# A change to a kernel

A Trainium2 kernel in raw Bass. Each change is traced through the code before it is run; then its result is given, and at the end why.

## The inputs

From the reference program:

~~~python
kernel_name = 'mk_adaln_ffn_d1_seqx_r4_6805c0'
~~~

The reference program's inputs, by name, type and shape:

~~~text
x: float32 [128, 64, 1024]
itok_B_78_3631: int32 [128]
L0_cond_log_dt: float32 [64]
L0_cond_C: float32 [64, 64, 2]
L0_cond_log_A_real: float32 [64, 64]
L0_cond_A_imag: float32 [64, 64]
L0_cond_D: float32 [64]
L0_ffn_router_weight: float32 [64, 1024]
L0_ffn_router_bias: float32 [64]
L0_ffn_expert_bias: float32 [64, 1024]
~~~

## The kernel

This version passes the check below. Parts that the changes do not touch are left out, as marked.

~~~python
from contextlib import ExitStack
import numpy as np
import concourse.bass as bass
from concourse import mybir
F32 = mybir.dt.float32
F32R = mybir.dt.float32r
I32 = mybir.dt.int32
ALU = mybir.AluOpType
ACT = mybir.ActivationFunctionType
P = 128
B, H, L = 128, 64, 1024
N, E, TOP = 64, 64, 8
NC = L // P
HALF = NC // 2
G = H // 2
UNROLL = 4
HB = 2 * UNROLL
NI, NA = 64, L // 64
NJ = NI + 2 * NA
ROW = P + L
ROUND = 1.5 * 2.0 ** 23
# ... lines 22 to 27 left out
def inverse_two_pi_parts():
    x = 1.0 / (2.0 * np.pi)
    c1 = np.round(x * 2 ** 14) / 2 ** 14
    c2 = np.round((x - c1) * 2 ** 26) / 2 ** 26
    return float(c1), float(c2), float(x - c1 - c2)
def build(nc, x, x_rev, lens, modes, d_skip, router, router_bias, expert_bias, steps, offsets, l_index,
          identity, out):
    ctx = ExitStack()
    with ctx:
        def sb(name, shape, dt=F32):
            return ctx.enter_context(nc.sbuf_tensor(name, shape, dt))
        def ps(name, shape):
# ... lines 40 to 54 stand in the diff
        len_f = sb("len_f", [P, B])
        l_idx = sb("l_idx", [P, NC])
        rwt = sb("rwt", [P, NC, E])
        rbias = sb("rbias", [P, 1])
        ebt = sb("ebt", [P, L])
        ebt_hi = sb("ebt_hi", [P, L], F32R)
        ebt_lo = sb("ebt_lo", [P, L], F32R)
# ... lines 62 to 68 stand in the diff
        escore = sb("escore", [P, 2, E])
        esum = sb("esum", [P, 2])
        rsum = sb("rsum", [P, 2])
        dropped = sb("dropped", [P, 2, E])
        kept = sb("kept", [P, 2, E])
        weight2 = sb("weight2", [P, 2, 2, E])
        weight_t = sb("weight_t", [P, 2 * B], F32R)
        md = sb("md", [P, 5, H])
        dsk = sb("dsk", [1, H])
        st = sb("st", [P, NJ])
        off = sb("off", [P, NJ])
        cx = sb("cx", [P, 24, H])
        qx = sb("qx", [P, 6, H])
        cb_hi = sb("cb_hi", [P, H], F32R)
        ci = sb("ci", [P, 2, H], I32)
        turn_hi = sb("turn_hi", [P, H])
        turn_lo = sb("turn_lo", [P, H])
        decay = sb("decay", [P, H])
        coef_own = sb("coef_own", [P, H])
        coef_oth = sb("coef_oth", [P, H])
        ph = sb("ph", [P, HB, NJ])
        ph_int = sb("ph_int", [P, HB, NJ])
        ph_lo = sb("ph_lo", [P, HB, NJ])
        dec = sb("dec", [P, HB, NI + NA])
        sn = sb("sn", [P, HB, NJ])
        ex = sb("ex", [P, HB, NI + NA])
        w_own = sb("w_own", [P, HB, NA])
# ... lines 96 to 103 stand in the diff
        bias_p = ps("bias_p", [P, 2, 2, 2 * B])
        logit_p = bank_t[:, 0:256]
        weight_p = bank_t[:, 256:512]
# ... lines 107 to 117 stand in the diff
        steps_loaded = sem("steps_loaded")
        consts_loaded = sem("consts_loaded")
        zeros_made = sem("zeros_made")
        pad_written = sem("pad_written")
        filter_written = sem("filter_written")
        const_step = sem("const_step")
        const_hi = sem("const_hi")
        mask_ready = sem("mask_ready")
# ... lines 126 to 129 left out
        head_dve = sem("head_dve")
        head_act = sem("head_act")
        tab_pool = sem("tab_pool")
        tab_dve = sem("tab_dve")
# ... lines 134 to 142 stand in the diff
        z_half = sem("z_half")
# ... lines 144 to 150 stand in the diff
        drop_done = sem("drop_done")
        kept_step = sem("kept_step")
# ... lines 153 to 156 left out
        expert_hi_ready = sem("expert_hi_ready")
        expert_lo_ready = sem("expert_lo_ready")
# ... lines 159 to 161 left out
        mixed = sem("mixed")
        final = sem("final")
        last_final = sem("last_final")
        block = ctx.enter_context(nc.Block())
        def run(eng, group, last):
            for g in range(UNROLL):
                group(g, 0, g)
            with eng.Fori(1, G // UNROLL - 1, 1) as it:
                for k in range(UNROLL):
                    group(it * UNROLL + k, it, k)
            for g in range(G - UNROLL, last):
                group(g, g // UNROLL, g % UNROLL)
        def bias_in(g, half):
            if isinstance(g, int) and g >= G - 2 and half == 1:
                return y[g % 2][:, :, :].rearrange("p (t q j) b -> p t q (j b)", t=2, q=2)
            return bias_p[:, :, :, :]
        def there(g):
            return 0 <= g < G if isinstance(g, int) else True
# ... lines 180 to 188 stand in the diff
            sp.dma_start(rwt[:, :, :], router).then_inc(consts_loaded, 16)
            sp.dma_start(rbias[:, :], router_bias).then_inc(consts_loaded, 16)
            sp.dma_start(ebt[:, :], expert_bias).then_inc(consts_loaded, 16)
            sp.dma_start(ident[:, :], identity).then_inc(consts_loaded, 16)
            sp.dma_start(us[1][:, :, :, :], x_rev[1]).then_inc(u_loaded[1], 16)
# ... lines 194 to 242 stand in the diff
            nc.gpsimd.memset(ones[:, :].bitcast(F32), 1.0).then_inc(zeros_made, 1)
            def tables(nb, c0=0, c1=HB, done=tab_pool):
                n = c1 - c0
                hs = slice(c0, c1) if isinstance(nb, int) and nb == 0 else bass.ts(nb, HB)
                if not (isinstance(nb, int) and nb == 0):
                    pool.wait_ge(tab_dve, 10 * nb)
                def along_steps(a, width=NJ):
                    return a[:, hs].unsqueeze(2).broadcast_to([P, n, width])
                def for_channels(a, width=NJ):
                    return a[:, 0:width].unsqueeze(1).broadcast_to([P, n, width])
                nc.gpsimd.tensor_tensor(ph[:, c0:c1, :], along_steps(turn_hi), for_channels(st), ALU.mult)\
                  .then_inc(done, 1)
                nc.gpsimd.tensor_tensor(ph_lo[:, c0:c1, :], along_steps(turn_lo), for_channels(st), ALU.mult)\
                  .then_inc(done, 1)
                pool.wait_ge(done, 4 * nb + 1)
                nc.gpsimd.tensor_tensor(ph[:, c0:c1, :], ph[:, c0:c1, :], for_channels(off), ALU.add)\
# ... lines 259 to 274 stand in the diff
                nc.gpsimd.tensor_tensor(o, a, b, op).then_inc(quotient_step, 1)
            pool.wait_ge(modes_loaded, 16)
# ... lines 277 to 284 left out
            step(5, q[2], q[2], q[3], ALU.subtract)
            step(6, q[4], c_im, are, ALU.mult)
            step(7, q[5], c_re, aim, ALU.mult)
            step(8, q[4], q[4], q[5], ALU.add)
# ... lines 289 to 311 stand in the diff
                act.wait_ge(u_loaded[k % 2], 32 * it + 16 * (k // 2) + 16)
                if not (isinstance(g, int) and g < 2):
                    act.wait_ge(conv_half, 4 * g - 4)
# ... lines 315 to 336 stand in the diff
            act.wait_ge(const_hi, 3)
            nc.scalar.activation(cx[:, 10, :], cx[:, 9, :], ACT.Sin, scale=TWO_PI).then_inc(const_hi, 1)
            nc.scalar.activation(cx[:, 11, :], cx[:, 9, :], ACT.Sin, scale=TWO_PI / 2).then_inc(const_hi, 1)
            act.wait_ge(head_pool, 4)
            nc.scalar.activation(ex[:, 0:2, :], dec[:, 0:2, :], ACT.Exp).then_inc(head_act, 1)
# ... lines 342 to 381 stand in the diff
                        ins = nc.scalar.activation(escore[:, j, :], token[:, j, :], ACT.Exp,
                                                   bias=neg_max[:, j:j + 1], accum_out=esum[:, j:j + 1])
# ... lines 384 to 389 stand in the diff
            steps_done = [0]
            def link(ins, behind=0):
                steps_done[0] += 1
                ins.then_inc(const_step, 1)
# ... lines 394 to 396 left out
            def ts(o, a, s1, s2, op0, op1, behind=0):
                link(nc.vector.tensor_scalar(o, a, s1, s2, op0, op1), behind)
            def stt(o, a, s, b, op0, op1, behind=0):
                link(nc.vector.scalar_tensor_tensor(o, a, s, b, op0, op1), behind)
            steady = (tab_pool, tab_dve, tab_act)
            head = (head_pool, head_dve, head_act)
            def reduce_phases(nb, c0, c1, from_pool, done, from_act, steps):
                t, whole, low = (a[:, c0:c1, :] for a in (ph, ph_int, ph_lo))
                for n in steps:
                    if n == 0:
                        dve.wait_ge(from_pool, 4 * nb + 3)
                    else:
                        dve.wait_ge(done, 10 * nb + n)
                    if n in (0, 3):
                        ins = nc.vector.tensor_scalar(whole, t, ROUND, ROUND, ALU.add, ALU.subtract)
                    elif n in (1, 4):
                        ins = nc.vector.tensor_tensor(t, t, whole, ALU.subtract)
                    else:
                        ins = nc.vector.tensor_tensor(t, t, low, ALU.add)
                    ins.then_inc(done, 1)
            def make_tables(nb, c0, c1, from_pool, done, from_act):
                n = c1 - c0
                hs = slice(c0, c1) if isinstance(nb, int) and nb == 0 else bass.ts(nb, HB)
                dve.wait_ge(from_act, 2 * nb + 2)
                if not (isinstance(nb, int) and nb == 0):
                    dve.wait_ge(filter_mm, UNROLL * nb)
                nc.vector.tensor_tensor(tab_v[:, c0:c1, :], sn[:, c0:c1, 0:NI], ex[:, c0:c1, 0:NI], ALU.mult)\
                  .then_inc(done, 1)
                nc.vector.tensor_tensor(w_own[:, c0:c1, :], sn[:, c0:c1, NI:NI + NA],
                                        coef_own[:, hs].unsqueeze(2).broadcast_to([P, n, NA]), ALU.mult)\
                  .then_inc(done, 1)
                nc.vector.tensor_tensor(w_oth[:, c0:c1, :], sn[:, c0:c1, NI + NA:NJ],
                                        coef_oth[:, hs].unsqueeze(2).broadcast_to([P, n, NA]), ALU.mult)\
                  .then_inc(done, 1)
                dve.wait_ge(done, 10 * nb + 8)
                nc.vector.tensor_tensor(w_own[:, c0:c1, :], w_own[:, c0:c1, :], w_oth[:, c0:c1, :], ALU.add)\
                  .then_inc(done, 1)
                dve.wait_ge(done, 10 * nb + 9)
# ... lines 435 to 460 left out
            dve.sem_inc(exps_ready, 1)
            tt(c[0], aim, dt, ALU.mult)
            dve.sem_inc(const_hi, 1)
            stt(decay[:, :], are, -1.0, dt, ALU.mult, ALU.mult)
            c1, c2, c3 = inverse_two_pi_parts()
# ... lines 466 to 482 left out
            ts(c[5], bh, c2, None, ALU.mult, ALU.bypass)
            tt(c[3], c[3], c[5], ALU.add, behind=1)
            stt(q, q, EXP_SERIES[2], rest, ALU.add, ALU.mult, behind=1)
            ts(turn_hi[:, :], c[3], ROUND18, ROUND18, ALU.add, ALU.subtract, behind=1)
            stt(q, q, EXP_SERIES[3], rest, ALU.add, ALU.mult, behind=1)
            tt(c[2], c[2], turn_hi[:, :], ALU.subtract, behind=1)
# ... lines 489 to 497 left out
            dve.sem_inc(turns_ready, 1)
            tt(c[8], turn_hi[:, :], turn_lo[:, :], ALU.add, behind=1)
            stt(c[18], two_k, -1.0, c[18], ALU.add, ALU.add, behind=1)
            ts(c[7], c[8], ROUND, ROUND, ALU.add, ALU.subtract)
            tt(c[9], c[8], c[7], ALU.subtract)
            dve.sem_inc(const_hi, 1)
# ... lines 504 to 507 left out
            reduce_phases(0, 0, 2, *head, steps=(0,))
# ... lines 509 to 511 left out
            reduce_phases(0, 0, 2, *head, steps=(1,))
            tt(c[20], c[19], c[17], ALU.mult, behind=1)
            reduce_phases(0, 0, 2, *head, steps=(2,))
            tt(c[5], c[6], c[21], ALU.mult, behind=1)
            reduce_phases(0, 0, 2, *head, steps=(3,))
            tt(c[20], c[20], c[18], ALU.add, behind=1)
            reduce_phases(0, 0, 2, *head, steps=(4,))
# ... lines 519 to 521 left out
            tt(coef_own[0:N, :], cx[0:N, 3, :], cx[0:N, 5, :], ALU.add, behind=1)
            stt(coef_own[N:P, :], cx[N:P, 3, :], -1.0, cx[N:P, 5, :], ALU.mult, ALU.subtract, behind=1)
# ... lines 524 to 531 stand in the diff
                                        u_hi[k % 2][:, :, :, :].bitcast(F32), ALU.subtract)\
                  .then_inc(u_lo_ready, 1)
# ... lines 534 to 550 stand in the diff
                nc.vector.tensor_scalar(neg_max[:, :], top8[:, :, 0], -1.0, None, ALU.mult, ALU.bypass)\
                  .then_inc(max_step, 1)
                for j in range(2):
# ... lines 554 to 559 stand in the diff
                nc.vector.scalar_tensor_tensor(kept[:, :, :], dropped[:, :, :], LOWEST, escore[:, :, :],
                                               ALU.is_equal, ALU.mult).then_inc(kept_step, 1)
                dve.wait_ge(kept_step, 2 * g + 2)
                if not (isinstance(g, int) and g == 0):
                    dve.wait_ge(weight_mm, g)
                nc.vector.tensor_tensor(weight2[:, :, :, :], kept[:, :, :].unsqueeze(2).broadcast_to([P, 2, 2, E]),
                                        rsum[:, :].unsqueeze(2).unsqueeze(3).broadcast_to([P, 2, 2, E]), ALU.mult)\
                  .then_inc(weights_ready, 1)
            def low_weights(g):
                dve.wait_ge(weight_hi_ready, g + 1)
                nc.vector.tensor_tensor(weight_t[E:P, :], weight_p[E:P, :], weight_t[E:P, :].bitcast(F32),
                                        ALU.subtract).then_inc(weight_t_ready, 1)
            def scale(g, k, half):
                dve.wait_ge(wsum_mm, g + 1)
                zv = zs[k % 4][:, half * HALF:(half + 1) * HALF, :, :].rearrange("p c j b -> p c (j b)")
                nc.vector.tensor_tensor(zv, zv, wsum_p.unsqueeze(1).broadcast_to([P, HALF, 2 * B]), ALU.mult)\
                  .then_inc(scaled, 1)
            def mix(g, k, half):
                cs = slice(half * HALF, (half + 1) * HALF)
                dve.wait_ge(scaled, 2 * g + half + 1)
                dve.wait_ge(bias_mm, 2 * g + half + 1)
                zv = zs[k % 4][:, cs, :, :].rearrange("p (q t) j b -> p q t (j b)", t=2)
                nc.vector.tensor_tensor(zv, zv, bias_in(g, half).rearrange("p t q n -> p q t n"), ALU.add)\
# ... lines 583 to 657 stand in the diff
        def _(pe):
            def filters_of(g, it, k):
                if isinstance(g, int) and g == 0:
                    pe.wait_ge(head_dve, 10)
                else:
                    pe.wait_ge(tab_dve, 10 * (it + k // UNROLL) + 10)
                    pe.wait_ge(k_copied, g)
                if not (isinstance(g, int) and g < 4):
                    pe.wait_ge(scaled, 2 * g - 6)
                for j in range(2):
                    hb = 2 * (k % UNROLL) + j
                    ins = nc.tensor.matmul(filter_p[:, j * NI:(j + 1) * NI], tab_w[:, hb, :], tab_v[:, hb, :],
                                           start=True, stop=True)
# ... lines 671 to 696 stand in the diff
                        ins = nc.tensor.matmul(logit_p[odd * E:(odd + 1) * E, :], rwt[:, 2 * q + odd, :],
                                               zs[k % 4][:, 2 * q + odd, :, :], start=(q == 0),
                                               stop=(q == NC // 2 - 1))
                ins.then_inc(logits_mm, 1)
            def tokens(g):
                pe.wait_ge(logit_t_ready, g + 1)
                for j in range(2):
                    ins = nc.tensor.transpose(token_p[:, j * P:(j + 1) * P], logit_t[:, j * B:(j + 1) * B],
                                              ident[:, :])
                ins.then_inc(token_mm, 1)
            def weights(g):
                pe.wait_ge(weights_ready, g + 1)
                if not (isinstance(g, int) and g == 0):
                    pe.wait_ge(weight_t_ready, g)
                for j in range(2):
                    ins = nc.tensor.transpose(weight_p[:, j * B:(j + 1) * B],
                                              weight2[:, j, :, :].rearrange("p t e -> p (t e)"), ident[:, :])
                ins.then_inc(weight_mm, 1)
            def weight_sums(g):
                if not (isinstance(g, int) and g == 0):
                    pe.wait_ge(scaled, 2 * g)
                pe.wait_ge(k_copied, min(g + 4, G) if isinstance(g, int) else g + 4)
                pe.wait_ge(weight_t_ready, g + 1)
                nc.tensor.matmul(wsum_p, ones[:, :], weight_t[:, :], start=True, stop=True)\
                  .then_inc(wsum_mm, 1)
            def bias(g, half):
                if isinstance(g, int) and g == 0 and half == 0:
                    pe.wait_ge(expert_lo_ready, 1)
                if isinstance(g, int) and g >= G - 2 and half == 1:
                    pe.wait_ge(z_half, 4 * G)
                elif not (isinstance(g, int) and g == 0 and half == 0):
                    pe.wait_ge(mixed, 2 * g + half)
                for q in range(2):
                    for odd in range(2):
                        cols = bass.ts(4 * half + 2 * q + odd, P)
                        nc.tensor.matmul(bias_in(g, half)[:, odd, q, :], ebt_hi[:, cols], weight_t[:, :],
                                         start=True, stop=False)
                        ins = nc.tensor.matmul(bias_in(g, half)[:, odd, q, :], ebt_lo[:, cols], weight_t[:, :],
# ... lines 735 to 750 stand in the diff
                    tokens(g - 1)
                if there(g - 2):
                    bias(g - 2, 1)
                convolve(g, it, k, 1, 0)
                if there(g + 2):
                    filters_of(g + 2, it, k + 2)
                convolve(g, it, k, 1, 1)
# ... lines 758 to 767 stand in the diff
            bias(G - 1, 0)
            bias(G - 1, 1)
def kernel(x, itok_B_78_3631, L0_cond_log_dt, L0_cond_C, L0_cond_log_A_real, L0_cond_A_imag, L0_cond_D,
# ... lines 771 to 780 left out
    modes = np.stack([np.broadcast_to(log_dt, (P, H)), twice(log_a), twice(a_im), twice(c_in[:, :, 0]),
                      twice(c_in[:, :, 1])], axis=1)
    steps = np.concatenate([np.arange(NI), NI * np.arange(NA), NI * np.arange(NA)])
    cosine_first = np.repeat([0.25, 0.0], N)[:, None]
    offsets = np.concatenate([np.broadcast_to(cosine_first, (P, NI + NA)),
                              np.broadcast_to(0.25 - cosine_first, (P, NA))], axis=1)
    by_group = x.reshape(B, G, 2, NC, P).transpose(1, 4, 3, 2, 0)
    sent = {
        "x": by_group.reshape(G, P, 2 * L),
        "x_rev": by_group[:, ::-1].reshape(G, P, 2 * L),
        "lens": np.broadcast_to(length, (P, B)),
        "modes": modes,
        "d_skip": d.reshape(1, H),
        "router": rw.reshape(E, NC, P).transpose(2, 1, 0),
        "router_bias": np.concatenate([rb, np.zeros(E, rb.dtype)]).reshape(P, 1),
        "expert_bias": np.concatenate([eb, eb], axis=0),
        "steps": np.broadcast_to(steps, (P, NJ)).astype(f32),
        "offsets": offsets.astype(f32),
        "l_index": (np.arange(P)[:, None] + P * np.arange(NC)[None, :]).astype(f32),
# ... lines 800 to 803 left out
    aps = {name: nc.dram_tensor(f"in_{name}", a.shape, mybir.dt.from_np(a.dtype), kind="ExternalInput").ap()
           for name, a in sent.items()}
    out = nc.dram_tensor("out_dram", (G, P, 2 * L), F32, kind="ExternalOutput").ap()
# ... lines 807 to 810 left out
~~~

## The check

Each version is built for the chip and then run in the instruction-level simulator with its race detector on. The run must end, and the outputs must be finite and agree with the reference within bounds. A version can fail by a data race, a semaphore race, a deadlock, NaN or inf, wrong values, a read of memory that it has not written, or a refusal by the build. The simulator fills memory that was never written with NaN and refuses most reads of bytes that still belong to an earlier tile.

## Change 1, to the kernel above

~~~diff
--- before.py
+++ after.py
@@ -40,15 +40,12 @@
             return ctx.enter_context(nc.psum_tensor(name, shape, F32))
         def sem(name):
             return ctx.enter_context(nc.semaphore(name))
-        filters = nc.dram_tensor("filters", [H, ROW], F32, kind="Internal").ap()
-        toeplitz = bass.AP(filters.tensor, filters.offset + 1, [[ROW, H], [1, P], [1, L]])
-        xs = [sb(f"xs{i}", [P, NC, 2, B]) for i in range(2)]
+        filters = nc.dram_tensor("filters", [H * 2, ROW], F32, kind="Internal").ap()
+        toeplitz = bass.AP(filters.tensor, filters.offset + 1, [[2 * ROW, H], [1, P], [ROW, 2], [1, L]])
         us = [sb(f"us{i}", [P, NC, 2, B]) for i in range(2)]
         u_hi = [sb(f"u_hi{i}", [P, NC, 2, B], F32R) for i in range(2)]
         u_lo = [sb(f"u_lo{i}", [P, NC, 2, B], F32R) for i in range(2)]
-        toe = [sb(f"toe{i}", [P, L]) for i in range(4)]
-        toe_hi = [sb(f"toe_hi{i}", [P, L], F32R) for i in range(2)]
-        toe_lo = [sb(f"toe_lo{i}", [P, L], F32R) for i in range(2)]
+        toe = [sb(f"toe{i}", [P, 2, L], F32R) for i in range(4)]
         zs = [sb(f"zs{i}", [P, NC, 2, B]) for i in range(4)]
         mask = sb("mask", [P, NC, B])
         len_i = sb("len_i", [P, B], I32)
@@ -62,7 +59,6 @@
         ident = sb("ident", [P, P])
         ones = sb("ones", [P, P], F32R)
         logit_t = sb("logit_t", [P, 2 * B])
-        halves = sb("halves", [P, 2, 2, E])
         token = sb("token", [P, 2, E])
         top8 = sb("top8", [P, 2, TOP])
         neg_max = sb("neg_max", [P, 2])
@@ -96,8 +92,9 @@
         w_oth = sb("w_oth", [P, HB, NA])
         tab_v = sb("tab_v", [P, HB, NI])
         tab_w = sb("tab_w", [P, HB, NA])
-        k_sb = sb("k_sb", [NA, 2, NI])
-        zeros = sb("zeros", [H, P])
+        k_full = sb("k_full", [NA, 2, NI])
+        k_parts = sb("k_parts", [NA, 2, 2, NI], F32R)
+        zeros = sb("zeros", [H * 2, P])
         y = [ps(f"y{i}", [P, NC, B]) for i in range(2)]
         bank_t = ps("bank_t", [P, 512])
         bank_s = ps("bank_s", [P, 512])
@@ -107,11 +104,10 @@
         token_p = bank_t[:, 0:256]
         wsum_p = bank_s[:, 0:256]
         filter_p = bank_s[0:NA, 256:384]
-        x_loaded = [sem(f"x_loaded{i}") for i in range(2)]
+        x_added = [sem(f"x_added{i}") for i in range(2)]
+        x_last_loaded = sem("x_last_loaded")
         u_loaded = [sem(f"u_loaded{i}") for i in range(2)]
         first_loaded = sem("first_loaded")
-        first_hi_ready = sem("first_hi_ready")
-        first_lo_ready = sem("first_lo_ready")
         toe_loaded = [sem(f"toe_loaded{i}") for i in range(4)]
         out_stored = [sem(f"out_stored{i}") for i in range(4)]
         modes_loaded = sem("modes_loaded")
@@ -134,9 +130,9 @@
         tab_act = sem("tab_act")
         filter_mm = sem("filter_mm")
         k_copied = sem("k_copied")
-        k_full = sem("k_full")
-        toe_hi_ready = sem("toe_hi_ready")
-        toe_lo_ready = sem("toe_lo_ready")
+        k_skipped = sem("k_skipped")
+        k_hi_ready = sem("k_hi_ready")
+        k_lo_ready = sem("k_lo_ready")
         u_hi_ready = sem("u_hi_ready")
         u_lo_ready = sem("u_lo_ready")
         conv_half = sem("conv_half")
@@ -144,7 +140,6 @@
         logits_mm = sem("logits_mm")
         logit_t_ready = sem("logit_t_ready")
         token_mm = sem("token_mm")
-        halves_ready = sem("halves_ready")
         token_ready = sem("token_ready")
         max_step = sem("max_step")
         exp_done = sem("exp_done")
@@ -180,9 +175,9 @@
         @block.sync
         def _(sp):
             sp.dma_start(md[:, :, :], modes).then_inc(modes_loaded, 16)
-            sp.dma_start(us[0][:, :, :, :], x_rev[0]).then_inc(u_loaded[0], 16)
             sp.dma_start(st[:, :], steps).then_inc(steps_loaded, 16)
             sp.dma_start(off[:, :], offsets).then_inc(steps_loaded, 16)
+            sp.dma_start(us[0][:, :, :, :], x_rev[0]).then_inc(u_loaded[0], 16)
             sp.dma_start(dsk[:, :], d_skip).then_inc(steps_loaded, 16)
             sp.dma_start(len_i[:, :], lens).then_inc(consts_loaded, 16)
             sp.dma_start(l_idx[:, :], l_index).then_inc(consts_loaded, 16)
@@ -194,49 +189,47 @@
             sp.wait_ge(zeros_made, 1)
             sp.dma_start(filters[:, 0:P], zeros[:, :]).then_inc(pad_written, 16)
             def write_filter(g):
-                sp.wait_ge(k_full, g + 1)
-                sp.dma_start(filters[bass.ts(g, 2), P:ROW].rearrange("s (a i) -> a s i", a=NA), k_sb[:, :, :])\
-                  .then_inc(filter_written, 16)
+                sp.wait_ge(k_lo_ready, g + 1)
+                sp.dma_start(filters[bass.ts(g, 4), P:ROW].rearrange("r (a i) -> a r i", a=NA),
+                             k_parts[:, :, :, :].bitcast(F32).rearrange("a s t i -> a (s t) i")).then_inc(filter_written, 16)
             def load_toeplitz(g, k):
+                sp.wait_ge(filter_written, 16 * g + 16)
                 for j in range(2):
                     slot = (2 * k + j) % 4
                     if not (isinstance(g, int) and g < 2):
-                        sp.wait_ge(toe_lo_ready, 2 * g + j - 3)
-                    if j == 0:
-                        sp.wait_ge(filter_written, 16 * g + 16)
-                    sp.dma_start(toe[slot][:, :], toeplitz[2 * g + j]).then_inc(toe_loaded[slot], 16)
+                        sp.wait_ge(conv_half, 4 * g - 6 + 2 * j)
+                    sp.dma_start(toe[slot][:, :, :].bitcast(F32), toeplitz[2 * g + j]).then_inc(toe_loaded[slot], 16)
             sp.wait_ge(pad_written, 16)
             write_filter(0)
             sp.wait_ge(filter_written, 16)
             for half in range(2):
                 cols = slice(half * L // 2, (half + 1) * L // 2)
-                sp.dma_start(toe[0][:, cols], toeplitz[0][:, cols])\
+                sp.dma_start(toe[0][:, :, cols].bitcast(F32), toeplitz[0][:, :, cols])\
                   .then_inc(toe_loaded[0] if half else first_loaded, 16)
-            sp.dma_start(toe[1][:, :], toeplitz[1]).then_inc(toe_loaded[1], 16)
-            write_filter(1)
+            sp.dma_start(toe[1][:, :, :].bitcast(F32), toeplitz[1]).then_inc(toe_loaded[1], 16)
             def group(g, it, k):
                 if there(g + 2):
                     sp.wait_ge(u_lo_ready, g + 1)
                     sp.dma_start(us[k % 2][:, :, :, :], x_rev[g + 2]).then_inc(u_loaded[k % 2], 16)
+                elif isinstance(g, int) and g == G - 2:
+                    sp.wait_ge(u_lo_ready, G - 1)
+                    sp.dma_start(us[0][:, :, :, :], x[G - 1]).then_inc(x_last_loaded, 16)
                 if there(g + 1):
+                    write_filter(g + 1)
                     load_toeplitz(g + 1, k + 1)
-                if there(g - 2):
-                    for half in range(2):
-                        if half == 1 and not there(g - 1):
-                            sp.wait_ge(last_final, 1)
-                        else:
-                            sp.wait_ge(final, 2 * g - 3 + half)
-                        cs = slice(half * HALF, (half + 1) * HALF)
-                        sp.dma_start(out[g - 2].rearrange("p (c n) -> p c n", c=NC)[:, cs, :],
-                                     zs[(k - 2) % 4][:, cs, :, :].rearrange("p c j b -> p c (j b)"))\
-                          .then_inc(out_stored[(k - 2) % 4], 16)
-                if there(g):
-                    sp.dma_start(xs[k % 2][:, :, :, :], x[g]).then_inc(x_loaded[k % 2], 16)
-                if there(g + 2):
-                    write_filter(g + 2)
+                if there(g - 3):
+                    sp.wait_ge(x_added[(k - 3) % 2], 32 * it + 16 * ((k - 3) // 2) + 16)
+                    sp.dma_start(out[g - 3], zs[(k - 3) % 4][:, :, :, :].rearrange("p c j b -> p (c j b)"))\
+                      .then_inc(out_stored[(k - 3) % 4], 16)
             run(sp, group, G + 2)
+            for half in range(2):
+                sp.wait_ge(last_final if half else final, 1)
+                cs = slice(half * HALF, (half + 1) * HALF)
+                sp.dma_start(out[G - 1].rearrange("p (c n) -> p c n", c=NC)[:, cs, :],
+                             zs[(G - 1) % 4][:, cs, :, :].rearrange("p c j b -> p c (j b)"))\
+                  .then_inc(out_stored[(G - 1) % 4], 16)
             for i in range(4):
-                sp.wait_ge(out_stored[i], 32 * (G // 4))
+                sp.wait_ge(out_stored[i], 16 * (G // 4) + (16 if i == (G - 1) % 4 else 0))
         @block.gpsimd
         def _(pool):
             nc.gpsimd.memset(zeros[:, :], 0.0).then_inc(zeros_made, 1)
@@ -259,16 +252,10 @@
                   .then_inc(done, 1)
                 nc.gpsimd.tensor_tensor(dec[:, c0:c1, :], along_steps(decay, NI + NA), for_channels(st, NI + NA),
                                         ALU.mult).then_inc(done, 1)
-            def residual(g, it, k, half):
-                cs = slice(half * HALF, (half + 1) * HALF)
-                pool.wait_ge(x_loaded[k % 2], 32 * it + 16 * (k // 2) + 16)
-                pool.wait_ge(mixed, 2 * g + half + 1)
-                nc.gpsimd.tensor_tensor(zs[k % 4][:, cs, :, :], zs[k % 4][:, cs, :, :], xs[k % 2][:, cs, :, :],
-                                        ALU.add).then_inc(final, 1)
-            def split_toeplitz(g, k, j):
-                pool.wait_ge(toe_hi_ready, 2 * g + j + 1)
-                nc.gpsimd.tensor_tensor(toe_lo[j][:, :], toe[(2 * k + j) % 4][:, :], toe_hi[j][:, :].bitcast(F32),
-                                        ALU.subtract).then_inc(toe_lo_ready, 1)
+            def add_x(g, k):
+                pool.wait_ge(mixed, 2 * g + 2)
+                nc.gpsimd.dma_start(zs[k % 4][:, :, :, :].rearrange("p c j b -> p (c j b)"), x[g], accum_op=ALU.add)\
+                  .then_inc(x_added[k % 2], 16)
             def step(n, o, a, b, op):
                 if n:
                     pool.wait_ge(quotient_step, n)
@@ -289,23 +276,19 @@
             pool.wait_ge(turns_ready, 1)
             pool.wait_ge(steps_loaded, 48)
             tables(0, 0, 2, head_pool)
+            pool.wait_ge(head_dve, 10)
             tables(0, 2, HB)
-            pool.wait_ge(u_hi_ready, 1)
-            nc.gpsimd.tensor_tensor(u_lo[0][:, :, :, :], us[0][:, :, :, :], u_hi[0][:, :, :, :].bitcast(F32),
-                                    ALU.subtract).then_inc(u_lo_ready, 1)
-            pool.wait_ge(toe_lo_ready, 1)
             def group(g, it, k):
-                if there(g):
-                    split_toeplitz(g, k, 1)
-                if there(g - 2):
-                    residual(g - 2, it, k - 2, 0)
-                if there(g + 1):
-                    split_toeplitz(g + 1, k + 1, 0)
-                if there(g - 2) and there(g - 1):
-                    residual(g - 2, it, k - 2, 1)
                 if k == 0 and there(g + UNROLL):
                     tables(it + 1)
-            run(pool, group, G + 2)
+                if there(g - 2):
+                    add_x(g - 2, k - 2)
+            run(pool, group, G + 1)
+            cs = slice(0, HALF)
+            pool.wait_ge(x_last_loaded, 16)
+            pool.wait_ge(mixed, 2 * G - 1)
+            nc.gpsimd.tensor_tensor(zs[(G - 1) % 4][:, cs, :, :], zs[(G - 1) % 4][:, cs, :, :], us[0][:, cs, :, :],
+                                    ALU.add).then_inc(final, 1)
         @block.scalar
         def _(act):
             def split(g, it, k):
@@ -315,22 +298,21 @@
                 nc.scalar.activation(u_hi[k % 2][:, :, :, :], us[k % 2][:, :, :, :], ACT.Copy)\
                   .then_inc(u_hi_ready, 1)
             def tables(nb, c0=0, c1=HB):
+                act.wait_ge(tab_pool, 4 * nb + 4)
+                nc.scalar.activation(ex[:, c0:c1, :], dec[:, c0:c1, :], ACT.Exp).then_inc(tab_act, 1)
                 act.wait_ge(tab_dve, 10 * nb + 5)
                 nc.scalar.activation(sn[:, c0:c1, :], ph[:, c0:c1, :], ACT.Sin, scale=TWO_PI).then_inc(tab_act, 1)
-                act.wait_ge(tab_pool, 4 * nb + 4)
-                nc.scalar.activation(ex[:, c0:c1, :], dec[:, c0:c1, :], ACT.Exp).then_inc(tab_act, 1)
             def take_filter(g):
+                act.wait_ge(filter_mm, g + 1)
+                if not (isinstance(g, int) and g == 0):
+                    act.wait_ge(k_lo_ready, g)
+                nc.scalar.activation(k_full[:, :, :].rearrange("a j i -> a (j i)"), filter_p, ACT.Copy)\
+                  .then_inc(k_copied, 1)
+            def round_filter(g):
+                act.wait_ge(k_skipped, g + 1)
                 if not (isinstance(g, int) and g == 0):
                     act.wait_ge(filter_written, 16 * g)
-                act.wait_ge(filter_mm, g + 1)
-                nc.scalar.activation(k_sb[:, :, :].rearrange("a j i -> a (j i)"), filter_p, ACT.Copy)\
-                  .then_inc(k_copied, 1)
-            def split_toeplitz(g, it, k, j):
-                slot = (2 * k + j) % 4
-                act.wait_ge(toe_loaded[slot], 32 * it + 16 * ((2 * k + j) // 4) + 16)
-                if not (isinstance(g, int) and g == 0):
-                    act.wait_ge(conv_half, 4 * g + 2 * j - 2)
-                nc.scalar.activation(toe_hi[j][:, :], toe[slot][:, :], ACT.Copy).then_inc(toe_hi_ready, 1)
+                nc.scalar.activation(k_parts[:, :, 0, :], k_full[:, :, :], ACT.Copy).then_inc(k_hi_ready, 1)
             act.wait_ge(const_hi, 1)
             nc.scalar.activation(cb_hi[:, :], cx[:, 0, :], ACT.Copy).then_inc(const_hi, 1)
             split(0, 0, 0)
@@ -342,40 +324,26 @@
             act.wait_ge(head_dve, 5)
             nc.scalar.activation(sn[:, 0:2, :], ph[:, 0:2, :], ACT.Sin, scale=TWO_PI).then_inc(head_act, 1)
             take_filter(0)
-            tables(0, 2)
+            round_filter(0)
             act.wait_ge(consts_loaded, 96)
             nc.scalar.activation(ebt_hi[:, :], ebt[:, :], ACT.Copy).then_inc(expert_hi_ready, 1)
-            for half in range(2):
-                cols = slice(half * L // 2, (half + 1) * L // 2)
-                act.wait_ge(toe_loaded[0] if half else first_loaded, 16)
-                nc.scalar.activation(toe_hi[0][:, cols], toe[0][:, cols], ACT.Copy).then_inc(first_hi_ready, 1)
-            act.wait_ge(first_hi_ready, 2)
-            act.sem_inc(toe_hi_ready, 1)
+            tables(0, 2)
             take_filter(1)
+            round_filter(1)
             def group(g, it, k):
                 if there(g - 2):
                     act.wait_ge(weight_mm, g - 1)
                     if not (isinstance(g, int) and g == 2):
                         act.wait_ge(bias_mm, 2 * (g - 2))
                     nc.scalar.activation(weight_t[:, :], weight_p, ACT.Copy).then_inc(weight_hi_ready, 1)
-                if there(g):
-                    split_toeplitz(g, it, k, 1)
+                if there(g + 1):
+                    split(g + 1, it, k + 1)
                 if there(g - 1):
                     act.wait_ge(logits_mm, g)
                     nc.scalar.activation(logit_t[:, :], logit_p, ACT.Identity, bias=rbias[:, 0:1])\
                       .then_inc(logit_t_ready, 1)
-                if there(g + 1):
-                    split(g + 1, it, k + 1)
                 if k == 2 and there(g + UNROLL - k):
                     tables(it + 1)
-                if there(g - 1):
-                    act.wait_ge(token_mm, g)
-                    if not (isinstance(g, int) and g == 1):
-                        act.wait_ge(token_ready, g - 1)
-                    nc.scalar.activation(halves[:, :, :, :].rearrange("p j t e -> p (j t e)"), token_p, ACT.Copy)\
-                      .then_inc(halves_ready, 1)
-                if there(g + 1):
-                    split_toeplitz(g + 1, it, k + 1, 0)
                 if there(g - 1):
                     act.wait_ge(max_step, 3 * g)
                     for j in range(2):
@@ -384,6 +352,7 @@
                     ins.then_inc(exp_done, 1)
                 if there(g + 2):
                     take_filter(g + 2)
+                    round_filter(g + 2)
             run(act, group, G + 2)
         @block.vector
         def _(dve):
@@ -524,8 +493,12 @@
             tt(coef_oth[:, :], c[8], c[7], ALU.subtract)
             def add_skip(g):
                 dve.wait_ge(k_copied, g + 1)
-                nc.vector.tensor_tensor(k_sb[0:1, :, 0], k_sb[0:1, :, 0], dsk[0:1, bass.ts(g, 2)], ALU.add)\
-                  .then_inc(k_full, 1)
+                nc.vector.tensor_tensor(k_full[0:1, :, 0], k_full[0:1, :, 0], dsk[0:1, bass.ts(g, 2)], ALU.add)\
+                  .then_inc(k_skipped, 1)
+            def split_filter(g):
+                dve.wait_ge(k_hi_ready, g + 1)
+                nc.vector.tensor_tensor(k_parts[:, :, 1, :], k_full[:, :, :], k_parts[:, :, 0, :].bitcast(F32),
+                                        ALU.subtract).then_inc(k_lo_ready, 1)
             def split(g, k):
                 dve.wait_ge(u_hi_ready, g + 1)
                 nc.vector.tensor_tensor(u_lo[k % 2][:, :, :, :], us[k % 2][:, :, :, :],
@@ -534,17 +507,19 @@
             def masked(g, it, k, j, half):
                 cs = slice(half * HALF, (half + 1) * HALF)
                 if j == 0 and half == 0 and not (isinstance(g, int) and g < 4):
-                    dve.wait_ge(out_stored[k], 32 * it)
+                    dve.wait_ge(out_stored[k], 16 * it)
                 dve.wait_ge(conv_half, 4 * g + 2 * j + half + 1)
                 nc.vector.tensor_tensor(zs[k][:, cs, j, :], y[j][:, cs, :], mask[:, cs, :], ALU.mult)\
                   .then_inc(z_half, 1)
             def add_logits(g):
-                dve.wait_ge(halves_ready, g + 1)
+                dve.wait_ge(token_mm, g + 1)
                 if not (isinstance(g, int) and g == 0):
                     dve.wait_ge(exp_done, g)
-                nc.vector.tensor_tensor(token[:, :, :], halves[:, :, 0, :], halves[:, :, 1, :], ALU.add)\
+                parts = token_p.rearrange("p (j t e) -> p j t e", j=2, t=2)
+                nc.vector.tensor_tensor(token[:, :, :], parts[:, :, 0, :], parts[:, :, 1, :], ALU.add)\
                   .then_inc(token_ready, 1)
-            def softmax(g):
+            def top(g):
+                dve.wait_ge(token_ready, g + 1)
                 for j in range(2):
                     nc.vector.max(top8[:, j, :], token[:, j, :]).then_inc(max_step, 1)
                 dve.wait_ge(max_step, 3 * g + 2)
@@ -554,6 +529,7 @@
                     ins = nc.vector.match_replace(out=dropped[:, j, :], in_to_replace=top8[:, j, :],
                                                   in_values=token[:, j, :], imm_value=LOWEST)
                 ins.then_inc(drop_done, 1)
+            def weigh(g):
                 dve.wait_ge(exp_done, g + 1)
                 nc.vector.reciprocal(rsum[:, :], esum[:, :]).then_inc(kept_step, 1)
                 dve.wait_ge(drop_done, g + 1)
@@ -583,75 +559,72 @@
                   .then_inc(mixed, 1)
             def last_residual():
                 cs = slice(HALF, NC)
-                dve.wait_ge(x_loaded[(G - 1) % 2], 16 * (G // 2))
+                dve.wait_ge(x_last_loaded, 16)
                 dve.wait_ge(mixed, 2 * G)
                 nc.vector.tensor_tensor(zs[(G - 1) % 4][:, cs, :, :], zs[(G - 1) % 4][:, cs, :, :],
-                                        xs[(G - 1) % 2][:, cs, :, :], ALU.add).then_inc(last_final, 1)
+                                        us[0][:, cs, :, :], ALU.add).then_inc(last_final, 1)
             make_tables(0, 0, 2, *head)
-            reduce_phases(0, 2, HB, *steady, steps=(0, 1))
             add_skip(0)
-            reduce_phases(0, 2, HB, *steady, steps=(2, 3, 4))
+            split_filter(0)
+            split(0, 0)
+            reduce_phases(0, 2, HB, *steady, steps=(0, 1, 2, 3, 4))
             dve.wait_ge(consts_loaded, 96)
             nc.vector.tensor_copy(len_f[:, :], len_i[:, :]).then_inc(mask_ready, 1)
             dve.wait_ge(mask_ready, 1)
             for cc in range(NC):
                 nc.vector.tensor_scalar(mask[:, cc, :], len_f[:, :], l_idx[:, cc:cc + 1], None, ALU.is_gt,
                                         ALU.bypass).then_inc(mask_ready, 1)
+            dve.wait_ge(mask_ready, 1 + NC)
             make_tables(0, 2, HB, *steady)
-            for half in range(2):
-                cols = slice(half * L // 2, (half + 1) * L // 2)
-                dve.wait_ge(first_hi_ready, half + 1)
-                nc.vector.tensor_tensor(toe_lo[0][:, cols], toe[0][:, cols], toe_hi[0][:, cols].bitcast(F32),
-                                        ALU.subtract).then_inc(first_lo_ready, 1)
-            dve.wait_ge(first_lo_ready, 2)
-            dve.sem_inc(toe_lo_ready, 1)
-            dve.wait_ge(mask_ready, 1 + NC)
-            dve.wait_ge(expert_hi_ready, 1)
-            nc.vector.tensor_tensor(ebt_lo[:, :], ebt[:, :], ebt_hi[:, :].bitcast(F32), ALU.subtract)\
-              .then_inc(expert_lo_ready, 1)
-            add_skip(1)
             def group(g, it, k):
                 tables_next = there(g + UNROLL - k)
                 if there(g - 2):
                     low_weights(g - 2)
+                if isinstance(g, int) and g == 0:
+                    add_skip(1)
                 masked(g, it, k, 0, 0)
+                if there(g + 1):
+                    split(g + 1, k + 1)
+                if there(g + 1):
+                    split_filter(g + 1)
+                if isinstance(g, int) and g == 0:
+                    dve.wait_ge(expert_hi_ready, 1)
+                    nc.vector.tensor_tensor(ebt_lo[:, :], ebt[:, :], ebt_hi[:, :].bitcast(F32), ALU.subtract)\
+                      .then_inc(expert_lo_ready, 1)
                 if there(g - 2):
                     scale(g - 2, k - 2, 0)
+                    mix(g - 2, k - 2, 0)
                     scale(g - 2, k - 2, 1)
-                    mix(g - 2, k - 2, 0)
-                if tables_next and k == 1:
-                    reduce_phases(it + 1, 0, HB, *steady, steps=(0, 1))
-                if there(g + 1):
-                    split(g + 1, k + 1)
-                masked(g, it, k, 0, 1)
                 if tables_next and k == 2:
                     make_tables(it + 1, 0, HB, *steady)
+                masked(g, it, k, 0, 1)
                 if there(g - 1):
                     add_logits(g - 1)
-                    dve.wait_ge(token_ready, g)
+                    top(g - 1)
                 if there(g - 2):
                     mix(g - 2, k - 2, 1)
                 if there(g - 1):
-                    softmax(g - 1)
-                if tables_next and k == 1:
-                    reduce_phases(it + 1, 0, HB, *steady, steps=(2, 3, 4))
+                    weigh(g - 1)
                 masked(g, it, k, 1, 0)
                 if there(g + 2):
                     add_skip(g + 2)
+                if tables_next and k == 0:
+                    reduce_phases(it + 1, 0, HB, *steady, steps=(0, 1))
+                if tables_next and k == 1:
+                    reduce_phases(it + 1, 0, HB, *steady, steps=(2, 3, 4))
                 masked(g, it, k, 1, 1)
             run(dve, group, G)
             low_weights(G - 2)
             scale(G - 2, UNROLL - 2, 0)
+            mix(G - 2, UNROLL - 2, 0)
+            add_logits(G - 1)
+            top(G - 1)
             scale(G - 2, UNROLL - 2, 1)
-            add_logits(G - 1)
-            dve.wait_ge(token_ready, G)
-            softmax(G - 1)
-            mix(G - 2, UNROLL - 2, 0)
+            weigh(G - 1)
+            mix(G - 2, UNROLL - 2, 1)
             low_weights(G - 1)
-            mix(G - 2, UNROLL - 2, 1)
             for half in range(2):
                 scale(G - 1, UNROLL - 1, half)
-            for half in range(2):
                 mix(G - 1, UNROLL - 1, half)
             last_residual()
         @block.tensor
@@ -671,26 +644,27 @@
                 ins.then_inc(filter_mm, 1)
             def convolve(g, it, k, j, half):
                 first = HALF * half
-                if isinstance(g, int) and g == 0 and j == 0:
-                    pe.wait_ge(first_lo_ready, half + 1)
-                elif half == 0:
-                    pe.wait_ge(toe_lo_ready, 2 * g + j + 1)
+                slot = (2 * k + j) % 4
+                if isinstance(g, int) and g == 0 and j == 0 and half == 0:
+                    pe.wait_ge(first_loaded, 16)
+                elif half == 0 or (isinstance(g, int) and g == 0):
+                    pe.wait_ge(toe_loaded[slot], 32 * it + 16 * (k // 2) + 16)
                 if half == 0 and j == 0:
                     pe.wait_ge(u_lo_ready, g + 1)
                 if not (isinstance(g, int) and g == 0):
                     pe.wait_ge(z_half, 4 * g + 2 * j + half - 3)
-                parts = ((toe_hi[j], u_hi[k % 2]), (toe_hi[j], u_lo[k % 2]), (toe_lo[j], u_hi[k % 2]))
+                parts = ((0, u_hi[k % 2]), (0, u_lo[k % 2]), (1, u_hi[k % 2]))
                 work = [(0, 0)] + [(d, p) for d in range(1, first + HALF) for p in range(3)] + [(0, 1), (0, 2)]
                 for n, (d, p) in enumerate(work):
-                    tile, u = parts[p]
+                    part, u = parts[p]
                     lo, hi = max(first, d), first + HALF
-                    ins = nc.tensor.matmul(y[j][:, lo:hi, :], tile[:, d * P:(d + 1) * P],
+                    ins = nc.tensor.matmul(y[j][:, lo:hi, :], toe[slot][:, part, d * P:(d + 1) * P],
                                            u[:, lo - d:hi - d, j, :], start=(n == 0), stop=(n == len(work) - 1))
                 ins.then_inc(conv_half, 1)
             def logits(g, k):
                 pe.wait_ge(z_half, 4 * g + 4)
                 if not (isinstance(g, int) and g == 0):
-                    pe.wait_ge(halves_ready, g)
+                    pe.wait_ge(token_ready, g)
                     pe.wait_ge(weight_t_ready, g)
                 for q in range(NC // 2):
                     for odd in range(2):
@@ -735,16 +709,16 @@
                                                start=False, stop=True)
                 ins.then_inc(bias_mm, 1)
             filters_of(0, 0, 0)
-            filters_of(1, 0, 1)
             pe.wait_ge(consts_loaded, 96)
             pe.wait_ge(zeros_made, 2)
             def group(g, it, k):
                 convolve(g, it, k, 0, 0)
-                if there(g - 2):
-                    weight_sums(g - 2)
+                if isinstance(g, int) and g == 0:
+                    filters_of(1, 0, 1)
                 if there(g - 1):
                     logits(g - 1, k - 1)
                 if there(g - 2):
+                    weight_sums(g - 2)
                     bias(g - 2, 0)
                 convolve(g, it, k, 0, 1)
                 if there(g - 1):
@@ -758,10 +732,10 @@
                 if there(g - 1):
                     weights(g - 1)
             run(pe, group, G)
+            logits(G - 1, UNROLL - 1)
             weight_sums(G - 2)
-            logits(G - 1, UNROLL - 1)
+            bias(G - 2, 0)
             tokens(G - 1)
-            bias(G - 2, 0)
             bias(G - 2, 1)
             weights(G - 1)
             weight_sums(G - 1)
~~~

### Trace

1. Diff in order.
- `filters` becomes [128, ROW], with high and low rows for each channel. `toe` becomes four [P,2,L] F32R tiles. `xs`, `toe_hi`, `toe_lo` and `halves` go.
- `k_full` and `k_parts` replace `k_sb`, and `zeros` grows to 128 rows.
- New semaphores are `x_added[2]`, `x_last_loaded`, `k_skipped`, `k_hi_ready` and `k_lo_ready`.
- SP writes both filter parts, loads both, stores one whole group three groups late, and loads the last x into `us[0]`.
- Pool drops the splits and, but for the first half of the last group, the residuals, and gains the accumulating DMA `add_x`.
- ACT gains `round_filter`, runs Exp before Sin, and loses the copy of `token_p`.
- DVE gains `split_filter`, reads `token_p` directly, and is reordered.
- PE reads `toe[slot][:, part, ...]`, and its calls are reordered.

2. Space. `xs` frees 16 KiB per partition. `toe` takes 4 x 8 = 32 KiB, equal to the old eight 4 KiB tiles. `halves` goes and `k_parts` adds 1 KiB. No space question remains.

3. Are the filter rows addressed correctly? Group g writes rows 4g..4g+3 in (s t) order. Channel 2g+j therefore has its high row at 2(2g+j) and its low row one after. The `toeplitz` steps are [2*ROW], [1,P], [ROW,2], [1,L], which match. The pad covers all 128 rows and SP waits `pad_written` 16 first. Addressing is right.

4. Can `k_parts` or `k_full` be overwritten early? `take_filter(g)` waits `k_lo_ready` g, so the split of g-1 has finished reading `k_full`. `round_filter(g)` waits `filter_written` 16g, so the previous store has read `k_parts`. `split_filter` waits `k_hi_ready` g+1, which follows `k_skipped` g+1. Every link is a completion wait, and this closes.

5. `toe` slots. Group 0 uses 0 and 1, group 1 uses 2 and 3, and group 2 reuses 0 and 1. For g=2 the waits are `conv_half` 2 and 4, exactly the two halves of each channel of group 0. At g=31 they are 118 and 120, the ends of both channels of group 29. The PE wait `32 * it + 16 * (k // 2) + 16` is 16 for g=0 and 1, 32 for g=2, and 256 for g=31 (it=7, k=3). The first half tile has its own `first_loaded`, and half 1 waits `toe_loaded[0]` 16. Closed.

6. Does Exp moved before Sin overwrite `ex` early? `tables(nb)` on ACT waits `tab_pool` 4nb+4. Pool passed `tab_dve` 10nb before those increments, so DVE has finished reading `ex`. For nb=0 the columns 2:HB are fresh. The head columns are covered by Pool's added `head_dve` 10 wait.

7. Deadlock, first trips. PE runs filters 0, convolve(0,0), then `filters_of(1)`, which needs `tab_dve` 10 and `k_copied` 1. DVE reaches `make_tables(0,2,HB)` without needing filter 1. ACT's `round_filter(1)` needs `k_skipped` 2, from DVE's `add_skip(1)` at the top of group 0. DVE's `split(1)` needs `u_hi_ready` 2, which ACT gives next. No cycle.

8. Middle trip g. DVE `mix(g-2,0)` needs PE `bias(g-2,0)`, issued before convolve(0,1) and needing `mixed` 2g-4 from group g-1. `filters_of(g+2)` needs `scaled` 2g-2, now reached before masked(0,1). `make_tables` at g=2 needs `filter_mm` 4, from PE group 1. In the tail, `tokens(31)` follows bias(30,0), whose `mixed` 60 is already there, and DVE runs mix(30,0) before `add_logits(31)`. No cycle.

9. Bank sharing. `filter_p` and `wsum_p` share `bank_s`. `weight_sums(g)` still waits `k_copied` g+4, and filters g waits `scaled` 2g-6. ACT's read and DVE's read stay apart. On `bank_t`, logits(g) waits `token_ready` g, and weights(g) waits `weights_ready`, after DVE's read of `token_p`. Ordered.

10. `add_x(g)` waits `mixed` 2g+2, and the store waits `x_added`. For g=4it+k the store's value is 16 at g=3, 32it-16 at k=0 and 240 at g=31, each the right count. The accumulating DMA is issued from GpSimd, as the Trainium skill's DMA page requires.
Final counts: slot 3 gets 7 x 16 + 2 x 16 = 144, and the other slots get 128. Both match the last waits.

11. Can two `add_x` on one semaphore be in flight? In steady state mix(g+2) follows masked(g+4), which waits the store of g and hence `x_added` for g. The tail differs. `add_x(28)` and `add_x(30)` share `x_added[0]`, and no masked(32) exists. masked(31) only waits store 27. Pool waits only `mixed` 62 before issuing `add_x(30)`. SP's wait for 240 before storing group 28 is thus not formally separated from the increments of `add_x(30)`. The DMA page warns that early increments of a later DMA can fill such a count. This is a possible semaphore race, with a very long practical gap between the two.

12. `us[0]` as the last x: the load waits `u_lo_ready` 31, after split(30) has read it. The two residual halves wait `x_last_loaded` and their `mixed` counts. Closed.

13. Operand legality in `add_logits`. The new lines are `parts = token_p.rearrange(...)` and `nc.vector.tensor_tensor(token[:, :, :], parts[:, :, 0, :], parts[:, :, 1, :], ALU.add)`. `token_p` is `bank_t[:, 0:256]`, so both tensor inputs lie in PSUM. Previously ACT copied them to `halves` in SBUF. The Trainium skill's PSUM page states that a VectorE instruction may take at most one tensor input from PSUM; with two, the second reads as zeros and no error is reported.

14. Effect. The t=0 half holds sums over even chunks plus the router bias, and the t=1 half holds sums over odd chunks. With the second read as zero, `token` loses half the router contraction. Top-8 selection and softmax weights change for every group from g=0. The values remain finite: `esum` is a sum of exponentials, and the expert bias and scale come out wrong.

15. Other two-input DVE operations: `scale`, `mix`, `masked` and `low_weights` each take one PSUM input. Only `add_logits` breaks the rule.

16. Weighing. The two-PSUM addition occurs on every schedule from the first group. By the stated behaviour it gives finite wrong router logits. A refusal of the operand by the build is the nearest alternative. The tail `x_added[0]` overlap is possible but weaker. The forecast is wrong values.

Verdict before the run: it gives wrong values (chance of passing: 35 in 100).

### Result

The version was refused by the build.

~~~text
AssertionError: tensor_tensor: in0 and in1 cannot both be in PSUM; an instruction reads at most one non-scalar input from PSUM (copy one to SBUF first)
  line 616, in _: run(dve, group, G)
  line 163, in run: group(g, 0, g)
  line 602, in group: add_logits(g - 1)
  line 519, in add_logits: nc.vector.tensor_tensor(token[:, :, :], parts[:, :, 0, :], parts[:, :, 1, :], ALU.add)\
~~~

## Trying a fix

Step 13 found this fault: `in0` and `in1` in the message are the two `parts` slices of `token_p`, raised from `add_logits(g - 1)` at line 519. A repair can put one half in SBUF first; `token` is free by then, and a wait or an explicit drain must separate copy and addition.

~~~diff
--- before.py
+++ after.py
@@ -141,4 +141,5 @@
         logit_t_ready = sem("logit_t_ready")
         token_mm = sem("token_mm")
+        odd_copied = sem("odd_copied")
         token_ready = sem("token_ready")
         max_step = sem("max_step")
@@ -517,5 +518,7 @@
                     dve.wait_ge(exp_done, g)
                 parts = token_p.rearrange("p (j t e) -> p j t e", j=2, t=2)
-                nc.vector.tensor_tensor(token[:, :, :], parts[:, :, 0, :], parts[:, :, 1, :], ALU.add)\
+                nc.vector.tensor_copy(token[:, :, :], parts[:, :, 1, :]).then_inc(odd_copied, 1)
+                dve.wait_ge(odd_copied, g + 1)
+                nc.vector.tensor_tensor(token[:, :, :], parts[:, :, 0, :], token[:, :, :], ALU.add)\
                   .then_inc(token_ready, 1)
             def top(g):
~~~

Each instruction now has one PSUM input. The copy follows `exp_done` g and, through `weigh(g - 1)`, `drop_done` g, so all earlier readers of `token` have finished. `odd_copied` rises once per group, and `token_ready` still follows both reads of `token_p`. The main risk is the fault of step 11, hidden so far: `add_x(30)` is ordered after neither the completion of `add_x(28)` nor the wait for 240. The race detector may well report it. Chance of passing: 42 in 100.

The patched version failed with a semaphore race.

~~~text
SemaphoreRace: Pool (I-525) increments semaphore 100:x_added0 from 240 to 256 and is not ordered after SP (I-378)'s wait for it >= 240, which can be met by Pool (I-521) (incremented it to 240) and also by this update: on hardware the wait may pass after either.
~~~

### A second try, on top of the first

The run shows the first fault gone: the build accepts `add_logits`, and the race that it hid now shows, as step 11 feared. Pool's I-521 is `add_x(28)`, raising `x_added[0]` to 240; I-525 is `add_x(30)`, raising it to 256; SP's I-378 waits for 240 before storing group 28. Earlier pairs are ordered because `mix(g + 2, ...)` follows `masked(g + 4, ...)`, which waits for the store of g. With G = 32 there is no `masked(32)`, so `add_x(30)` waits only for `mixed` 62. A repair can order its increments after the wait or after those that the wait counts. A Pool wait for 240 in `add_x` at `G - 2` does the latter without involving SP. `x_added[1]` needs none: `add_x(29)` still follows `masked(31)` and store 27.

~~~diff
--- before.py
+++ after.py
@@ -255,4 +255,6 @@
                                         ALU.mult).then_inc(done, 1)
             def add_x(g, k):
+                if isinstance(g, int) and g == G - 2:
+                    pool.wait_ge(x_added[0], 16 * (G // 2 - 1))
                 pool.wait_ge(mixed, 2 * g + 2)
                 nc.gpsimd.dma_start(zs[k % 4][:, :, :, :].rearrange("p c j b -> p (c j b)"), x[g], accum_op=ALU.add)\
~~~

Groups 0, 2 to 28 give 15 increments of 16, so 240 can be reached only when `add_x(28)` has landed, and `add_x(30)` then starts after it. Pool has already issued that DMA, so the wait adds no cycle. The tail passes `g` as a Python integer, so the condition holds there once. Other `x_added` pairs, `out_stored` counts and the `us[0]` reuse appear ordered; a further hidden race or wrong values remain possible. Chance of passing: 83 in 100.

The patched version passed the check.

The runs confirm both repairs: after the first try the build accepted `add_logits`, and with the second the check passed, though the patched version was not run on a chip. The patch cures both faults. It gives up any overlap between `add_x(28)` and `add_x(30)`, and each group takes one more VectorE instruction and wait. `x_added[1]` needs no such wait. The second hunk was not run without the first.

## Why change 1 failed

The first fault falls under a limit that the builder asserts: an instruction reads at most one non-scalar input from PSUM. The Trainium skill's PSUM page gives the same limit for VectorE. Before the change `halves` in SBUF held both inputs.

The second fault falls under the rule for a wait for at least a count. An increment that the wait did not count is safe when it is ordered after the wait, or after the increments that the wait counted. Being issued from one Pool queue gives two DMAs neither order, since their packets may be spread over several engines. Before the change each `residual` was a Pool instruction and no DMA accumulated into `zs`.

On a chip. The build refuses this version, so no program exists and nothing reaches a chip.

The trace in hindsight. Step 13 found the right line and rule, but steps 14 and 16 drew the wrong outcome. Step 14 took the second input reading as zeros, which describes the chip, as the outcome of the check. Step 16 then ranked the refusal only as the nearest alternative, although the check lists a refusal by the build among its failures and both operands are plainly views of `bank_t`, visible while building. The weight of 35 in 100 on passing sits badly with a two-PSUM addition that step 16 itself places on every schedule.

Step 11 was right, and more firmly than it put it: the run after the first try reported the very pair that it named. Step 16 called that overlap "possible but weaker". The long practical gap does not count for the check, because it asks for an order and not for a distance in time. The patched version supplies the order in `add_x`, at `G - 2` alone.

To carry over. When a change drops a copy from PSUM to SBUF, check which memory every tensor input of the new VectorE reader lies in. If two lie in PSUM in an instruction such as `tensor_tensor`, expect this build to refuse it, whatever a skill page says the silicon would return. When DMAs share a semaphore, check the tail too, where the later group whose wait ordered them may not exist.
